# A change to a kernel

A Trainium2 kernel in raw Bass. Each change is traced through the code before it is run; then its result is given, and at the end why.

## The kernel

This version passes the check below. Parts that the changes do not touch are left out, as marked.

~~~python
from contextlib import ExitStack
import numpy as np
import concourse.bass as bass
from concourse import mybir
F32 = mybir.dt.float32
# ... lines 6 to 11 stand in the diff
P = 128
STOP = 99
class Signal:
    def __init__(self, sem, unit, credit):
        self.sem, self.unit, self.credit = sem, unit, credit
    def at(self, count):
        return count * self.unit + self.credit * self.unit
    def again(self, total):
        return Signal(self.sem, self.unit, self.credit + total)
def build(nc, L0_attn_x, L0_attn_W_pe, L0_attn_b_pe, L0_attn_stt_energy, L0_attn_W_fc, L0_attn_gamma,
# ... lines 22 to 25 left out
    NB, L, D = L0_attn_x.shape
    T = NB * L
    NT = T // P
    TPB = L // P
# ... lines 30 to 32 left out
    HG = 4
# ... lines 34 to 38 left out
    with ExitStack() as ctx:
        def sb(name, *shape, dt=F32):
            return ctx.enter_context(nc.sbuf_tensor(name, list(shape), dt))
        def signal(name, unit=1, credit=0):
# ... lines 43 to 48 left out
        bank = [banks[:, i, :] for i in range(8)]
        X = sb("X", P, NT, D)
        XN = sb("XN", P, NT, D)
        ident = sb("ident", P, P)
# ... lines 53 to 67 left out
        ve = sb("ve", P, NT)
        std = sb("std", P, NT)
# ... lines 70 to 73 left out
        rstd = sb("rstd", P, NT)
        shift = sb("shift", P, NT)
        arena = sb("arena", P, 30000)
        def view(at, *shape, dt=None):
            n = int(np.prod(shape))
            v = arena[:, at:at + n]
            if dt is not None:
                v = v.bitcast(dt)
            if len(shape) == 1:
                return v
            names = "abcdef"[:len(shape)]
            return v.rearrange(f"p ({' '.join(names)}) -> p {' '.join(names)}",
                               **{n: s for n, s in zip(names[1:], shape[1:])})
# ... lines 87 to 172 left out
        shift_ready = signal("shift_ready")
# ... lines 174 to 224 left out
        gate_mm = averaged.again(NB)
# ... lines 226 to 231 left out
        HID = L1_attn_ttt_gate.shape[1]
        HC = HID // P
        NH2 = 2 * H
        QK = view(0, NT, 2 * D)
        NE = L1_ffn_W1.shape[0]
        VN = view(2 * T // P * D, NT, D + NE)
        VN_END = 2 * T // P * D + NT * (D + NE)
# ... lines 239 to 265 left out
        folded = ci_turned.again(NB)
        router_x = sb("router_x", P, NT, NE)
        router_b = sb("router_b", P, NE)
# ... lines 269 to 276 left out
        v_biased = h_ready.again(NT)
# ... lines 278 to 287 left out
        waited = signal("waited")
# ... lines 289 to 291 left out
        k_saved = [signal(f"k_saved{s}", 16, credit=1) for s in range(2)]
        kT_saved = [signal(f"kT_saved{s}", 16, credit=1) for s in range(2)]
        qT_saved = [signal(f"qT_saved{s}", 16, credit=1) for s in range(2)]
        STEPS = 2
        LR = 0.1
        NS_A, NS_B, NS_C, NS_ITERS = 3.4445, -4.775, 2.0315, 5
        GRAD_SCALE = 2.0 / (T * D)
        NORM_EPS = 1e-7 / GRAD_SCALE
        Wg_ = sb("ttt_gate_w", P, HID)
        Wv_ = sb("ttt_val_w", P, HID)
        Wp_ = sb("ttt_proj_w", P, HC, D)
        WpT = sb("ttt_proj_wT", P, HID)
# ... lines 304 to 317 stand in the diff
        junk = view(o7 + 8 * HID, HID)
        o7 += 9 * HID
        nsQ, nsM, nsC = (view(o7 + i * 3 * P, 3, P) for i in range(3))
        nsB = view(o7 + 9 * P, 2, 3, P)
        o7 += 15 * P
        NS_K = NS_B / (2 * NS_C)
        NS_E = NS_A - NS_B * NS_B / (4 * NS_C)
        kI = sb("kI", P, P)
        eI = sb("eI", P, P)
        MAT_ORDER = (1, 2, 0)
        gsm = sb("gsm", P, 12, 4)
# ... lines 329 to 334 stand in the diff
               "C", "M", "A_mm", "upd_mm", "upd", "pT_mm", "pT", "ident")}
        wpT_mm = e_inv.again(NB * NG)
        wpT_ready = signal("wpT_ready")
        w_proj = sb("w_proj", P, D + NE)
        b_proj = sb("b_proj", P, D)
        PW = sb("PW", P, HC, D + NE)
# ... lines 341 to 344 left out
        f_h = view(5 * L, 2, HC, L)
# ... lines 346 to 352 left out
        xb_ready = signal("xb_ready")
        x3_ready = signal("x3_ready", credit=2)
        FF = L1_ffn_W1.shape[2]
        TOPK = 2
        ROUTE_PREFIX = 15
        CAP = -(-(12 * T * TOPK) // (10 * NE))
        FCH = FF // P
        CT = -(-CAP // P)
# ... lines 361 to 371 left out
        before = sb("before", P, P)
        REGION = NE * CAP
        ROWS = TOPK * REGION
        RW = D + 3
        FR, ZR = 19, 15
        fill = view(25500, FR, RW)
        zeros = view(25500 + FR * RW, ZR * RW)
# ... lines 379 to 406 left out
        buf_dram = nc.dram_tensor("expert_in_scratch", (ROWS, RW), F32, kind="Internal").ap()
        out_rows_dram = out.rearrange("b t d -> (b t) d")
        rt = {"raw": xT5_mm.again(NB), "lx": xT5_ready.again(NB), "logits": res_ready.again(NB), "apart": logits_shifted,
              "gated": e_exp.again(NB * NG + NT), "step": fp4_step.again(9 + 4 * NB), "prefix_mm": wqT_mm.again(2),
              "choice": x_level.again(2 * NB), "place": nrm_step.again(7 * NB), "scale": unit_ready.again(NB),
              "index": wq_ready.again(5), "ve": ln["ve"].again(8), "inv": ln["std"].again(8),
              "xn": ln["out"].again(3 * NT), "put": q_scaled, "counted": q_ready}
        N_FILLED = 6 + REGION // (P * FR) + 1
        fill_made = signal("fill_made")
        rt_made = signal("rt_made")
        filled = band_in[2].again(HG * NB)
# ... lines 418 to 447 left out
        yo_put = [signal(f"yo_put{s}", 16) for s in range(3)]
# ... lines 449 to 452 left out
        YO_FIRST = 1
# ... lines 454 to 457 left out
        def by_tiles(engine, body):
            body(0, 0)
            body(1, 1)
            with engine.Fori(0, 3) as i:
                for c in range(2, 10):
                    body(8 * i + c, c)
            for n in range(26, NT):
                body(n, n)
# ... lines 466 to 472 left out
        GN_FIRST, LN_FIRST, GN_LAST, LN_LAST, LN3_FIRST, LN3_LAST = range(6)
# ... lines 474 to 492 left out
            v.tensor_scalar(v_e, t1, eps, None, ALU.add).then_inc(ln["ve"].sem, ln["ve"].unit)
# ... lines 494 to 497 left out
            dve.wait_ge(ln["std"].sem, ln["std"].at(CHAIN_OF[r]))
# ... lines 499 to 526 left out
            v.tensor_scalar(v_e, t0, eps, None, ALU.add).then_inc(ln["ve"].sem, ln["ve"].unit)
        def lot_root(act, lot):
            n0, n1 = LOTS[lot]
            act.wait_ge(ln["ve"].sem, ln["ve"].at(3 + lot))
            nc.scalar.activation(std[:, n0:n1], ve[:, n0:n1], ACT.Sqrt).then_inc(ln["std"].sem, ln["std"].unit)
# ... lines 532 to 537 left out
            dve.wait_ge(ln["std"].sem, ln["std"].at(3 + lot))
# ... lines 539 to 564 left out
            act.wait_ge(ln["ve"].sem, ln["ve"].at(CHAIN_OF[r]))
            nc.scalar.activation(std[:, n0:n1], ve[:, n0:n1], ACT.Sqrt).then_inc(ln["std"].sem, ln["std"].unit)
# ... lines 567 to 690 left out
        def by_pairs(engine, count, body):
            with engine.Fori(0, count // 2) as i:
                for s in range(2):
                    body(2 * i + s, s)
            if count % 2:
                body(count - 1, 0)
# ... lines 697 to 699 left out
        def _(sp):
# ... lines 701 to 709 left out
            for half in range(2):
                sp.dma_start(in_rows[NG + half:NG + half + 1], bass.AP(L0_attn_b_pe.tensor, L0_attn_b_pe.offset + half * K, [[0, 1], [0, HG], [1, K]])).then_inc(first_in.sem, first_in.unit)
# ... lines 712 to 734 left out
            def band_load(b, g):
# ... lines 736 to 738 left out
                for j in range(HG):
                    at = j * BL * GW
                    rows_ = band_rows(b, g)[at:at + BL * (GW - 1)].rearrange("(p x) -> p x", p=BL)
                    skewed = bass.AP(rows_.tensor, rows_.offset, [[GW - 1, BL], [1, GW]])
# ... lines 743 to 748 left out
                band_load(b, NG - 1)
                if b == 0:
                    later_consts()
# ... lines 752 to 757 stand in the diff
                    sp.dma_start(kT_l[:, s, :], kT_dram[bass.ds(g, 1)].rearrange("g p t -> (g p) t")).then_inc(k_load[s].sem, k_load[s].unit)
# ... lines 759 to 765 stand in the diff
                        sp.wait_ge(k_saved[g % 2].sem, k_saved[g % 2].at(g // 2 + 1))
                        load_k(g, g % 2)
                    for g in range(NB + 1):
# ... lines 769 to 771 left out
                        if g:
                            save(k_dram, kBs, kB_ready, k_saved, g - 1)
                        if g == 4:
                            sp.wait_ge(kqT_mm.sem, kqT_mm.at(4))
                            saved_k(0)
                            saved_k(1)
                    for g in range(2, NB):
# ... lines 779 to 799 stand in the diff
                sp.dma_start(qT_l[:, s, :], qT_dram[bass.ds(g, 1)].rearrange("g p t -> (g p) t")).then_inc(q_load[s].sem, q_load[s].unit)
            by_pairs(sp, NB, load_q)
            o_v = out.rearrange("b (p c) d -> p b (c d)", c=TPB)
# ... lines 803 to 808 left out
            sp.wait_ge(f_hr.sem, f_hr.at(NB * HC))
            sp.wait_ge(f_o.sem, f_o.at(NB))
            def load_w(e, s):
                sp.wait_ge(ex["y_mm"].sem, ex["y_mm"].at((e - 1) * 3))
                sp.dma_start(W1_l[:, s:s + 1, :], L1_ffn_W1[bass.ds(e, 1)].rearrange("e d f -> d e f")).then_inc(w_load[s].sem, w_load[s].unit)
                sp.dma_start(W2_l[:, s], L1_ffn_W2[bass.ds(e, 1)].rearrange("e (c p) d -> p (e c) d", p=P)).then_inc(w_load[s].sem, w_load[s].unit)
            def load_rows(e, s):
                sp.wait_ge(ex["tr"].sem, ex["tr"].at((e - 1) * 3))
                sp.sem_inc(waited.sem, 1)
                sp.wait_ge(at_ready.sem, at_ready.at(e - 1))
                sp.sem_inc(waited.sem, 1)
                sp.wait_ge(merged.sem, merged.at(e - 1))
                sp.sem_inc(waited.sem, 1)
                full = (CT - 1) * P
                for k, dst in ((0, bn_l), (1, b2_l)):
                    rows = buf_dram[bass.ds(e * CAP + k * REGION, CAP), :]
# ... lines 825 to 846 left out
        def _(pool):
# ... lines 848 to 973 left out
            pool.wait_ge(ln["ve"].sem, ln["ve"].at(3 + LN_LAST))
            pool.tensor_tensor(out=std[:, n0:n1], in0=ve[:, n0:n1], in1=minus_half[:, 0:1].to_broadcast([P, n1 - n0]), op=ALU.pow).then_inc(ln["std"].sem, ln["std"].unit)
# ... lines 976 to 987 left out
            def unit_scaled(g):
# ... lines 989 to 992 left out
                pool.tensor_tensor(out=v, in0=v, in1=heads.rearrange("p (a b) -> p a b", a=TPB).unsqueeze(3).to_broadcast([P, TPB, NH2, HD]), op=ALU.mult).then_inc(unit_ready.sem, unit_ready.unit)
            for g in range(NB):
# ... lines 995 to 1000 left out
                pool.tensor_tensor(out=sum_sq[:, g * TPB * NH2:(g + 1) * TPB * NH2].unsqueeze(2),
# ... lines 1002 to 1004 left out
            unit_scaled(NB - 2)
            for s in range(2):
                pool.wait_ge(k_saved[s].sem, k_saved[s].at(NB // 2))
# ... lines 1008 to 1031 stand in the diff
            def scatter(a):
                pool.indirect_dma_start(
                    out=buf_dram, out_offset=bass.IndirectOffsetOnAxis(ap=put_at[:, a:a + 1], axis=0),
                    in_=XR[:, a // TOPK, :], in_offset=None, bounds_check=last_row, oob_is_err=False).then_inc(scattered.sem, scattered.unit)
            pool.wait_ge(filled.sem, filled.at(N_FILLED))
            GA = TPB * TOPK
            last_row = pool.to_reg(ROWS - 1)
            for g in range(1, NB + 2):
                if g <= NB:
                    pool.wait_ge(rt["ve"].sem, rt["ve"].at(g))
# ... lines 1042 to 1049 left out
            last_token = pool.to_reg(T - 1)
            for e in range(NE):
                s = e % 2
                for q in range(3):
                    pool.wait_ge(yo_put[q].sem, yo_put[q].at(YO_BASE[q] + ISSUED[q] * e))
                for j in range(CT):
                    q, r = j // 4, P if j < CT - 1 else CL
                    pool.wait_ge(y_scaled.sem, y_scaled.at(CT * e + j + 1))
                    pool.indirect_dma_start(
                        out=out_rows_dram, out_offset=bass.IndirectOffsetOnAxis(ap=y_at[0:r, s, j:j + 1], axis=0),
                        in_=yo[0:r, q, j % 4, :], in_offset=None, bounds_check=last_token, oob_is_err=False, compute_op=ALU.add).then_inc(yo_put[q].sem, yo_put[q].unit)
        @block.scalar
        def _(act):
# ... lines 1063 to 1066 left out
            act.wait_ge(shift_ready.sem, shift_ready.at(1))
            def normalised(b):
                if not 0 <= b < NB:
                    return
                if b == FIRST_TILES // TPB:
                    act.wait_ge(shift_ready.sem, shift_ready.at(2))
# ... lines 1073 to 1259 left out
            def turned_back(g):
                act.wait_ge(kB_mm.sem, kB_mm.at(g + 1))
                act.wait_ge(k_saved[g % 2].sem, k_saved[g % 2].at(g // 2))
                nc.scalar.activation(kBs[:, g % 2, :], bank[1][:], ACT.Copy).then_inc(kB_ready.sem, kB_ready.unit)
            normalised5(0)
            xT5_copy(0)
            lot_root(act, LN3_LAST)
# ... lines 1267 to 1279 left out
            def proj_turned(r):
                act.wait_ge(ns["pT_mm"].sem, ns["pT_mm"].at(r))
                nc.scalar.activation(Wp_[:].rearrange("p c d -> p (c d)"), bank[7][:], ACT.Copy).then_inc(ns["pT"].sem, ns["pT"].unit)
            for r in range(STEPS):
                def sigmoid(n, c):
                    N, q = r * NT + n, c % 2
# ... lines 1286 to 1304 stand in the diff
                    act.wait_ge(ns["grad"].sem, ns["grad"].at(3 * r + m + 1))
                    if 3 * r + m:
                        act.wait_ge(ns["sq"].sem, ns["sq"].at(3 * r + m))
# ... lines 1308 to 1310 left out
                if r == 0:
                    act.wait_ge(fold_mm.sem, fold_mm.at(1))
                    nc.scalar.activation(b1_T[:], bank[7][:, 3 * P:3 * P + NE * FCH], ACT.Copy).then_inc(ex["b1"].sem, ex["b1"].unit)
                    nc.scalar.activation(junk[:, 0:2 * P], bank[7][:, 0:2 * P], ACT.Copy).then_inc(folded.sem, folded.unit)
                    act.wait_ge(fold_mm.sem, fold_mm.at(2))
                    nc.scalar.activation(w_proj[:, D:], bank[7][:, 2 * P:2 * P + NE], ACT.Copy).then_inc(folded.sem, folded.unit)
                    nc.scalar.activation(router_b[:], bank[7][:, 2 * P + NE:2 * P + 2 * NE], ACT.Copy).then_inc(folded.sem, folded.unit)
                for it in range(NS_ITERS):
                    z = 3 * ((NS_ITERS - 1) * r + it)
                    if it:
                        for m in range(3):
                            act.wait_ge(ns["M_mm"].sem, ns["M_mm"].at(z - 3 + m + 1))
                            nc.scalar.activation(nsM[:, m, :], bank[m][:, 0:P], ACT.Copy).then_inc(ns["M"].sem, ns["M"].unit)
                nc.scalar.activation(gsm[:, 10, 0:1], ones[:, 0:1], ACT.Sigmoid if r < STEPS - 1 else ACT.Silu)
# ... lines 1325 to 1371 left out
        def _(pe):
            pe.wait_ge(made2.sem, made2.at(1))
            pe.wait_ge(made.sem, made.at(4))
            def turn(b):
# ... lines 1376 to 1543 left out
            for i in range(NB + 4):
                if i < NB:
                    pe.wait_ge(xT5_ready.sem, xT5_ready.at(i + 1))
                    for j in range(TPB):
                        if j == TPB - 1 and i + 1 < NB:
                            xT5_transposes(i + 1)
                        if i:
                            pe.wait_ge(v_biased.sem, v_biased.at((i - 1) * TPB + j + 1))
# ... lines 1552 to 1556 left out
            pe.wait_ge(v_biased.sem, v_biased.at(NT))
            pe.wait_ge(kB_ready.sem, kB_ready.at(NB))
            pe.wait_ge(qT_ready.sem, qT_ready.at(NB))
            def mm(out_, lhsT, rhs, start=True, stop=True):
                return nc.tensor.matmul(out_, lhsT, rhs, start=start, stop=stop)
            for r in range(STEPS):
                def slot(c):
                    return (c // TPB) % 2, c % TPB
                def hidden_a(n, c):
                    N, (s, j) = r * NT + n, slot(c)
                    pe.wait_ge(tt["s"].sem, tt["s"].at(N))
# ... lines 1568 to 1575 stand in the diff
                    mm(bank[6][:], k_l[:, s, j, :], t_da[:, c % 2, :], start=c == 0, stop=n is NT - 1).then_inc(tt["gG"].sem, tt["gG"].unit)
                def grad_val(n, c):
                    s, j = slot(c)
# ... lines 1579 to 1616 stand in the diff
                    if isinstance(n, int):
                        pe.wait_ge(k_load[s].sem, k_load[s].at(NB * r + 2 * (n // (2 * TPB)) + 2))
                    else:
                        pe.wait_ge(k_load[s].sem, k_load[s].at(NB * r + 2 * (c // (2 * TPB)) + 2 + loop_i(n, c) * 2))
                def loop_i(n, c):
                    return iteration[0]
                group_loaded(0, 0)
                if r:
                    pe.wait_ge(ns["upd"].sem, ns["upd"].at(3 * r - 2))
                hidden_a(0, 0)
# ... lines 1627 to 1632 stand in the diff
                    pe.wait_ge(ex["b1"].sem, ex["b1"].at(1))
# ... lines 1634 to 1639 stand in the diff
                with pe.Fori(0, 3) as i:
                    iteration[0] = i
                    for c in range(2, 10):
                        tile_(8 * i + c, c)
                for n in range(26, NT):
                    tile_(n, n)
                grad_gate(NT - 1, NT - 1)
                grad_val(NT - 1, NT - 1)
                pe.wait_ge(tt["db"].sem, tt["db"].at((r + 1) * NT))
                for m in range(3):
                    pe.wait_ge(ns["grad"].sem, ns["grad"].at(3 * r + m + 1))
                    for c in range(HC):
                        t = nc.tensor.transpose(bank[1 + m][:, c * P:(c + 1) * P], GR[:, m, c * P:(c + 1) * P], ident[:])
# ... lines 1653 to 1655 left out
                mm(bank[0][:, 0:3], ones[:], gsm[:, 0, 0:3]).then_inc(ns["ssum"].sem, ns["ssum"].unit)
                for m in range(3):
                    pe.wait_ge(ns["gT"].sem, ns["gT"].at(3 * r + m + 1))
                    pe.wait_ge(ns["grad"].sem, ns["grad"].at(3 * r + 3))
                    for c in range(HC):
                        t = mm(bank[4 + m][:, 0:P], GT[:, m, c, :], GT[:, m, c, :], start=c == 0, stop=c == HC - 1)
                    t.then_inc(ns["gram_mm"].sem, ns["gram_mm"].unit)
                if r == 0:
                    for i in range(2):
                        pe.wait_ge(yo_put[i].sem, yo_put[i].at(YO_FIRST))
                    nc.tensor.transpose(bank[7][:, 3 * P:3 * P + NE * FCH], b1_n[:], ident[0:NE * FCH, 0:NE * FCH])
                    nc.tensor.transpose(bank[7][:, 0:P], w_proj[:, 0:D], ident[:])
                    nc.tensor.transpose(bank[7][:, P:2 * P], b_proj[:], ident[:]).then_inc(fold_mm.sem, fold_mm.unit)
                    pe.wait_ge(folded.sem, folded.at(1))
                    mm(bank[7][:, 2 * P:2 * P + NE], junk[:, 0:P], w_router)
                    mm(bank[7][:, 2 * P + NE:2 * P + 2 * NE], junk[:, P:2 * P], w_router).then_inc(fold_mm.sem, fold_mm.unit)
                for it in range(NS_ITERS):
                    z, y = 3 * (NS_ITERS * r + it), 3 * ((NS_ITERS - 1) * r + it)
                    for m in range(3):
                        pe.wait_ge(ns["Q"].sem, ns["Q"].at(z + m + 1))
                        mm(bank[4 + m][:, 0:P], nsQ[:, m, :], nsQ[:, m, :]).then_inc(ns["Q2"].sem, ns["Q2"].unit)
                    if it < NS_ITERS - 1:
                        for m in range(3):
                            pe.wait_ge(ns["B"].sem, ns["B"].at(z + m + 1))
                            mm(bank[4 + m][:, P:2 * P], nsQ[:, m, :], nsB[:, it % 2, m, :]).then_inc(ns["C_mm"].sem, ns["C_mm"].unit)
# ... lines 1681 to 1795 left out
        def _(dve):
# ... lines 1797 to 1975 left out
            def bias_qkv(g):
                for j in range(TPB):
# ... lines 1978 to 1980 left out
                    nc.vector.tensor_tensor(VN[:, n, :], bank[2 + j][:, 2 * D:3 * D + NE], b_qkv[:, 2 * D:3 * D + NE], ALU.add).then_inc(v_biased.sem, v_biased.unit)
            def unit(g):
                heads = sum_sq[:, g * TPB * NH2:(g + 1) * TPB * NH2]
                root, m0, r0, squared, off, r_sq = (nrm[:, g % 2, k, :] for k in range(6))
                dve.wait_ge(root_ready.sem, root_ready.at(g + 1))
                nc.vector.tensor_tensor(m0, root, root_least[:, 0:1].to_broadcast([P, TPB * NH2]), ALU.add).then_inc(nrm_step.sem, nrm_step.unit)
                nc.vector.tensor_tensor(squared, root, root, ALU.mult).then_inc(nrm_step.sem, nrm_step.unit)
                dve.wait_ge(nrm_step.sem, nrm_step.at(7 * g + 2))
                nc.vector.reciprocal(r0, m0).then_inc(nrm_step.sem, nrm_step.unit)
                nc.vector.tensor_tensor(off, heads, squared, ALU.subtract).then_inc(nrm_step.sem, nrm_step.unit)
                dve.wait_ge(nrm_step.sem, nrm_step.at(7 * g + 4))
                nc.vector.tensor_tensor(r_sq, r0, r0, ALU.mult).then_inc(nrm_step.sem, nrm_step.unit)
# ... lines 1993 to 1995 left out
                nc.vector.scalar_tensor_tensor(heads, m0, 1.0, r0, ALU.add, ALU.mult).then_inc(nrm_step.sem, nrm_step.unit)
# ... lines 1997 to 2002 left out
                nc.vector.tensor_tensor(v, v, heads.rearrange("p (a b) -> p a b", a=TPB).unsqueeze(3).to_broadcast([P, TPB, NH2, HD]), ALU.mult).then_inc(unit_ready.sem, unit_ready.unit)
# ... lines 2004 to 2007 left out
                if i >= 2:
                    unit(i - 2)
            dve.wait_ge(kT_ready.sem, kT_ready.at(NB))
# ... lines 2011 to 2048 stand in the diff
                for m in range(3):
                    dve.wait_ge(ns["gT_mm"].sem, ns["gT_mm"].at(3 * r + m + 1))
                    nc.vector.tensor_copy(GT[:, m].rearrange("p c k -> p (c k)"), bank[1 + m][:]).then_inc(ns["gT"].sem, ns["gT"].unit)
# ... lines 2052 to 2069 left out
                if r == 0:
                    dve.wait_ge(ns["ident"].sem, ns["ident"].at(1))
                for m in range(3):
                    dve.wait_ge(ns["gram_mm"].sem, ns["gram_mm"].at(3 * r + m + 1))
                    nc.vector.scalar_tensor_tensor(out=nsQ[:, m, :], in0=bank[4 + m][:, 0:P], scalar=gsm[:, 8, m:m + 1], in1=kI[:], op0=ALU.mult, op1=ALU.add).then_inc(ns["Q"].sem, ns["Q"].unit)
                for it in range(NS_ITERS):
                    z, y = 3 * (NS_ITERS * r + it), 3 * ((NS_ITERS - 1) * r + it)
                    for m in range(3):
                        dve.wait_ge(ns["Q2"].sem, ns["Q2"].at(z + m + 1))
                        nc.vector.scalar_tensor_tensor(out=nsB[:, it % 2, m, :], in0=bank[4 + m][:, 0:P], scalar=NS_C, in1=eI[:], op0=ALU.mult, op1=ALU.add).then_inc(ns["B"].sem, ns["B"].unit)
                    if it < NS_ITERS - 1:
                        for m in range(3):
                            dve.wait_ge(ns["C_mm"].sem, ns["C_mm"].at(y + m + 1))
                            nc.vector.scalar_tensor_tensor(out=nsC[:, m, :], in0=nsB[:, it % 2, m, :], scalar=-NS_K, in1=bank[4 + m][:, P:2 * P], op0=ALU.mult, op1=ALU.add).then_inc(ns["C"].sem, ns["C"].unit)
                        for m in range(3):
                            dve.wait_ge(ns["A_mm"].sem, ns["A_mm"].at(y + m + 1))
                            TT(nsQ[:, m, :], bank[4 + m][:, 3 * P:4 * P], kI[:], ALU.add).then_inc(ns["Q"].sem, ns["Q"].unit)
# ... lines 2087 to 2099 left out
                    dve.wait_ge(rt["lx"].sem, rt["lx"].at(3))
# ... lines 2101 to 2115 left out
                TT(powers[:, 0, :], gs[:, 5, :], gs[:, 6, :], ALU.add).then_inc(rt["ve"].sem, rt["ve"].unit)
# ... lines 2117 to 2250 left out
            def expert(e, i, s, last=False):
                full, rest = slice(0, CT - 1), slice(CT - 1, CT)
# ... lines 2253 to 2323 left out
~~~

## The check

Each version is built for the chip and then run in the instruction-level simulator with its race detector on. The run must end, and the outputs must be finite and agree with the reference within bounds. A version can fail by a data race, a semaphore race, a deadlock, NaN or inf, wrong values, a read of memory that it has not written, or a refusal by the build. The simulator fills memory that was never written with NaN and refuses most reads of bytes that still belong to an earlier tile. The race detector takes semaphore waits and drains, with what follows from them, as order. Queue order serves between TensorE's matmuls and transposes, except in the row-tile case below; on another engine it does not order a compute instruction's write after an earlier compute instruction's read, whatever the distance. It also counts as data races, when nothing orders them, two engines on one PSUM bank and 32-partition quadrant, reads included; two matmuls from different row tiles of one tiling mode into one bank and quadrant; and two Pool instructions in which different Q7 cores both read or both write the same 16 partitions, the cores being counted from each operand's start partition. A wait on an engine's compute instruction covers its earlier compute instructions. Most reads of SBUF or PSUM bytes last written under another tensor's name are refused, padding included.

## Change 1, to the kernel above

~~~diff
--- before.py
+++ after.py
@@ -6,6 +6,7 @@
 I32 = mybir.dt.int32
 BF16 = mybir.dt.bfloat16
 U32 = mybir.dt.uint32
+U16 = mybir.dt.uint16
 ALU = mybir.AluOpType
 ACT = mybir.ActivationFunctionType
 AX = mybir.AxisListType
@@ -304,14 +305,20 @@
         o6 = VN_END
         kT_l = view(0, 2, L)
         k_l = view(2 * L, 2, TPB, P)
-        t_sig, t_s, t_u, t_w = (view(4 * L + i * 2 * HID, 2, HID) for i in range(4))
+        t_sig = view(4 * L, 2, HID)
+        t_s = view(4 * L + 2 * HID, 4, HID)
+        t_u = view(4 * L + 6 * HID, HID)
+        t_w = view(4 * L + 7 * HID, HID)
+        h_halves = view(4 * L + 8 * HID, 2, HID)
+        hT_halves = view(4 * L + 10 * HID, 2, HID)
+        assert 4 * L + 12 * HID <= 2 * T // P * D
         hT = view(VN_END, 2, HID)
         t_da = view(VN_END + 2 * HID, 2, HID)
         t_db = view(VN_END + 4 * HID, 2, HID)
-        t_h = view(VN_END + 6 * HID, 2, HID)
-        t_dp = view(VN_END + 8 * HID, 2, D)
-        t_dpT = view(VN_END + 8 * HID + 2 * D, 2, D)
-        o7 = VN_END + 8 * HID + 4 * D
+        t_h = view(VN_END + 6 * HID, 4, HID)
+        t_dp = view(VN_END + 10 * HID, 2, D)
+        t_dpT = view(VN_END + 10 * HID + 2 * D, 2, D)
+        o7 = VN_END + 10 * HID + 4 * D
         t_m = view(o7, 2, HID)
         GR = view(o7 + 2 * HID, 3, HID)
         GT = view(o7 + 5 * HID, 3, HC, P)
@@ -329,6 +336,8 @@
         assert o7 <= 30000, o7
         tt = {k: signal(f"ttt_{k}", credit=5) for k in
               ("a", "sig", "s", "b", "h", "hT_mm", "hT", "pred", "dp", "dpT_mm", "dpT", "dh", "u", "w", "m", "da", "db", "gP", "gG", "gV")}
+        h_split = gate_mm.again(NT)
+        h_turned = k_saved[0].again(NB // 2)
         k_load = [signal(f"k_load{s}", 16) for s in range(2)]
         ns = {k: signal(f"ns_{k}") for k in
               ("grad", "sq", "ssum", "root", "small", "inv", "gT_mm", "gT", "gram_mm", "Q", "Q2", "B", "C_mm", "M_mm",
@@ -752,6 +761,21 @@
             def save(dram, staged, ready, saved, g):
                 sp.wait_ge(ready.sem, ready.at(g + 1))
                 sp.dma_start(dram[g:g + 1].rearrange("g p t -> (g p) t"), staged[:, g % 2, :]).then_inc(saved[g % 2].sem, saved[g % 2].unit)
+            def fill_rows():
+                sp.wait_ge(fill_made.sem, fill_made.at(4))
+                n_filled = 0
+                for r0 in range(0, REGION // (P * ZR) * P * ZR, P * ZR):
+                    sp.dma_start(buf_dram[r0:r0 + P * ZR, :].rearrange("(p r) w -> p (r w)", p=P), zeros[:, 0:ZR * RW]).then_inc(filled.sem, filled.unit)
+                    n_filled += 1
+                rest = REGION % (P * ZR)
+                sp.dma_start(buf_dram[REGION - rest:REGION, :].rearrange("(p r) w -> p (r w)", r=2), zeros[0:rest // 2, 0:2 * RW]).then_inc(filled.sem, filled.unit)
+                n_filled += 1
+                for r0 in range(REGION, REGION + REGION // (P * FR) * P * FR, P * FR):
+                    sp.dma_start(buf_dram[r0:r0 + P * FR, :].rearrange("(p r) w -> p (r w)", p=P), fill.rearrange("p r w -> p (r w)")).then_inc(filled.sem, filled.unit)
+                    n_filled += 1
+                rest = REGION % (P * FR)
+                sp.dma_start(buf_dram[ROWS - rest:, :], fill[0:rest, 0, :]).then_inc(filled.sem, filled.unit)
+                assert rest <= P and n_filled + 1 == N_FILLED
             for r in range(STEPS):
                 def load_k(g, s):
                     sp.wait_ge(tt["b"].sem, tt["b"].at(r * NT + (g - 1) * TPB))
@@ -759,7 +783,10 @@
                     sp.wait_ge(tt["gV"].sem, tt["gV"].at(r * NT + (g - 1) * TPB))
                     sp.dma_start(k_l[:, s].rearrange("p c d -> p (c d)"), k_dram[bass.ds(g, 1)].rearrange("g p t -> (g p) t")).then_inc(k_load[s].sem, k_load[s].unit)
                 if r:
-                    by_pairs(sp, NB, load_k)
+                    for g in range(NB):
+                        load_k(g, g % 2)
+                        if g == 1:
+                            fill_rows()
                 else:
                     def saved_k(g):
                         sp.wait_ge(kT_saved[g % 2].sem, kT_saved[g % 2].at(g // 2 + 1))
@@ -779,21 +806,6 @@
                         saved_k(g)
                     for s in range(2):
                         sp.wait_ge(qT_saved[s].sem, qT_saved[s].at(NB // 2))
-                if r == 0:
-                    sp.wait_ge(fill_made.sem, fill_made.at(3))
-                    n_filled = 0
-                    for r0 in range(0, REGION // (P * ZR) * P * ZR, P * ZR):
-                        sp.dma_start(buf_dram[r0:r0 + P * ZR, :].rearrange("(p r) w -> p (r w)", p=P), zeros[:, 0:ZR * RW]).then_inc(filled.sem, filled.unit)
-                        n_filled += 1
-                    rest = REGION % (P * ZR)
-                    sp.dma_start(buf_dram[REGION - rest:REGION, :].rearrange("(p r) w -> p (r w)", r=2), zeros[0:rest // 2, 0:2 * RW]).then_inc(filled.sem, filled.unit)
-                    n_filled += 1
-                    for r0 in range(REGION, REGION + REGION // (P * FR) * P * FR, P * FR):
-                        sp.dma_start(buf_dram[r0:r0 + P * FR, :].rearrange("(p r) w -> p (r w)", p=P), fill.rearrange("p r w -> p (r w)")).then_inc(filled.sem, filled.unit)
-                        n_filled += 1
-                    rest = REGION % (P * FR)
-                    sp.dma_start(buf_dram[ROWS - rest:, :], fill[0:rest, 0, :]).then_inc(filled.sem, filled.unit)
-                    assert rest <= P and n_filled + 1 == N_FILLED
             sp.wait_ge(tt["gV"].sem, tt["gV"].at(STEPS * NT))
             def load_q(g, s):
                 sp.wait_ge(f_ab.sem, f_ab.at((g - 1) * HC))
@@ -1008,24 +1020,50 @@
                 pool.wait_ge(kT_saved[s].sem, kT_saved[s].at(NB // 2))
                 pool.wait_ge(qT_saved[s].sem, qT_saved[s].at(NB // 2))
             pool.wait_ge(nrm_step.sem, nrm_step.at(7 * NB))
-            pool.wait_ge(yo_put[1].sem, yo_put[1].at(YO_FIRST))
-            with pool.Fori(0, NB) as g:
-                pool.tensor_tensor(out=X[:, bass.ds(g * TPB, TPB), :], in0=X[:, bass.ds(g * TPB, TPB), :],
-                                               in1=b_proj[:].unsqueeze(1).to_broadcast([P, TPB, D]), op=ALU.add).then_inc(xb_ready.sem, xb_ready.unit)
-            pool.memset(fill[:, :, 0:D], 0.0).then_inc(fill_made.sem, fill_made.unit)
-            pool.memset(fill[:, :, D + 1:], 0.0)
-            pool.iota(fill[:, :, D], [[0, FR]], base=T, channel_multiplier=0, allow_small_or_imprecise_dtypes=True).then_inc(fill_made.sem, fill_made.unit)
-            pool.memset(zeros, 0.0).then_inc(fill_made.sem, fill_made.unit)
-            pool.tensor_scalar(eI[:], ident[:], NS_E, None, ALU.mult)
-            pool.tensor_scalar(kI[:], ident[:], NS_K, None, ALU.mult).then_inc(ns["ident"].sem, ns["ident"].unit)
-            pool.wait_ge(shift_ready.sem, shift_ready.at(3 + LN3_LAST))
-            pool.wait_ge(v_biased.sem, v_biased.at(NT))
-            pool.tensor_tensor(out=std[:], in0=ve[:], in1=rstd[:], op=ALU.mult).then_inc(rt["lx"].sem, rt["lx"].unit)
-            pool.wait_ge(rt["lx"].sem, rt["lx"].at(1))
-            pool.tensor_tensor(out=router_x[:], in0=VN[:, :, D:], in1=std[:].unsqueeze(2).to_broadcast([P, NT, NE]), op=ALU.mult).then_inc(rt["lx"].sem, rt["lx"].unit)
-            pool.wait_ge(rt["lx"].sem, rt["lx"].at(2))
-            pool.wait_ge(folded.sem, folded.at(3))
-            pool.tensor_tensor(out=router_x[:], in0=router_x[:], in1=router_b[:].unsqueeze(1).to_broadcast([P, NT, NE]), op=ALU.add).then_inc(rt["lx"].sem, rt["lx"].unit)
+            def bias_added(g):
+                pool.tensor_tensor(out=X[:, g * TPB:(g + 1) * TPB, :], in0=X[:, g * TPB:(g + 1) * TPB, :],
+                                   in1=b_proj[:].unsqueeze(1).to_broadcast([P, TPB, D]), op=ALU.add).then_inc(xb_ready.sem, xb_ready.unit)
+            def between_tiles(r, n):
+                if r == 0:
+                    if n == 26:
+                        pool.memset(fill[:, 0:10, :], 0.0).then_inc(fill_made.sem, fill_made.unit)
+                    elif n == 27:
+                        pool.memset(fill[:, 10:FR, :], 0.0).then_inc(fill_made.sem, fill_made.unit)
+                    elif n == 28:
+                        pool.wait_ge(fill_made.sem, fill_made.at(2))
+                        pool.iota(fill[:, :, D], [[0, FR]], base=T, channel_multiplier=0, allow_small_or_imprecise_dtypes=True).then_inc(fill_made.sem, fill_made.unit)
+                        pool.tensor_scalar(eI[:], ident[:], NS_E, None, ALU.mult)
+                        pool.tensor_scalar(kI[:], ident[:], NS_K, None, ALU.mult).then_inc(ns["ident"].sem, ns["ident"].unit)
+                    elif n == 29:
+                        pool.memset(zeros, 0.0).then_inc(fill_made.sem, fill_made.unit)
+                elif n >= 26:
+                    bias_added(n - 26)
+            for r in range(STEPS):
+                def split(n, c):
+                    if isinstance(n, int) and n < 2:
+                        return
+                    N, turned_ = r * NT + n, r * (NT - 2) + n - 2
+                    pool.wait_ge(h_turned.sem, h_turned.at(turned_ + 1 - 2))
+                    pool.sem_inc(waited.sem, 1)
+                    pool.wait_ge(tt["h"].sem, tt["h"].at(N + 1))
+                    pool.sem_inc(waited.sem, 1)
+                    pool.tensor_copy(h_halves[:, c % 2, :].bitcast(U16).rearrange("p (u k) -> p u k", u=2),
+                                     t_h[:, c % 4, :].bitcast(U16).rearrange("p (k u) -> p u k", u=2)).then_inc(h_split.sem, h_split.unit)
+                    if isinstance(n, int):
+                        between_tiles(r, n)
+                by_tiles(pool, split)
+                if r == 0:
+                    pool.wait_ge(shift_ready.sem, shift_ready.at(3 + LN3_LAST))
+                    pool.wait_ge(v_biased.sem, v_biased.at(NT))
+                    pool.wait_ge(yo_put[1].sem, yo_put[1].at(YO_FIRST))
+                    pool.tensor_tensor(out=std[:], in0=ve[:], in1=rstd[:], op=ALU.mult).then_inc(rt["lx"].sem, rt["lx"].unit)
+                    pool.wait_ge(rt["lx"].sem, rt["lx"].at(1))
+                    pool.tensor_tensor(out=router_x[:], in0=VN[:, :, D:], in1=std[:].unsqueeze(2).to_broadcast([P, NT, NE]), op=ALU.mult).then_inc(rt["lx"].sem, rt["lx"].unit)
+                    pool.wait_ge(rt["lx"].sem, rt["lx"].at(2))
+                    pool.wait_ge(folded.sem, folded.at(3))
+                    pool.tensor_tensor(out=router_x[:], in0=router_x[:], in1=router_b[:].unsqueeze(1).to_broadcast([P, NT, NE]), op=ALU.add).then_inc(rt["lx"].sem, rt["lx"].unit)
+            bias_added(6)
+            bias_added(7)
             pool.wait_ge(ns["upd"].sem, ns["upd"].at(3 * STEPS))
             pool.iota(XR[:, :, D], [[L, NB], [1, TPB]], base=0, channel_multiplier=TPB, allow_small_or_imprecise_dtypes=True).then_inc(ns["ident"].sem, ns["ident"].unit)
             pool.wait_ge(ns["ident"].sem, ns["ident"].at(2))
@@ -1286,19 +1324,47 @@
                     act.wait_ge(tt["a"].sem, tt["a"].at(N + 1))
                     act.wait_ge(tt["w"].sem, tt["w"].at(N + 1 - 2))
                     nc.scalar.activation(t_sig[:, q, :], bank[0][:], ACT.Sigmoid).then_inc(tt["sig"].sem, tt["sig"].unit)
-                def tile_(n, c):
+                def turn_halves(n, c):
+                    act.wait_ge(h_split.sem, h_split.at(r * (NT - 2) + n - 1))
+                    act.sem_inc(waited.sem, 1)
+                    act.wait_ge(tt["hT"].sem, tt["hT"].at(r * NT + n + 1 - 2))
+                    act.sem_inc(waited.sem, 1)
+                    act.dma_start_transpose(hT_halves[:, c % 2, :].bitcast(BF16).rearrange("p (b t) -> p b t", t=P),
+                                            h_halves[:, c % 2, :].bitcast(BF16)).then_inc(h_turned.sem, h_turned.unit)
+                def halves_joined(n, c):
+                    act.wait_ge(h_turned.sem, h_turned.at(r * (NT - 2) + n - 1))
+                    act.wait_ge(tt["pred"].sem, tt["pred"].at(r * NT + n + 1 - 2))
+                    nc.scalar.activation(hT[:, c % 2, :].bitcast(U16).rearrange("p (k u) -> p u k", u=2),
+                                         hT_halves[:, c % 2, :].bitcast(U16).rearrange("p (u k) -> p u k", u=2), ACT.Copy).then_inc(tt["hT"].sem, tt["hT"].unit)
+                def first_turned(n):
+                    N = r * NT + n
+                    act.wait_ge(tt["hT_mm"].sem, tt["hT_mm"].at(2 * r + n + 1))
+                    act.wait_ge(tt["pred"].sem, tt["pred"].at(N + 1 - 2))
+                    nc.scalar.activation(hT[:, n, :], bank[4][:], ACT.Copy).then_inc(tt["hT"].sem, tt["hT"].unit)
+                def residual_turned(n, c):
                     N, q = r * NT + n, c % 2
-                    act.wait_ge(tt["hT_mm"].sem, tt["hT_mm"].at(N + 1))
-                    act.wait_ge(tt["pred"].sem, tt["pred"].at(N + 1 - 2))
-                    nc.scalar.activation(hT[:, q, :], bank[2][:], ACT.Copy).then_inc(tt["hT"].sem, tt["hT"].unit)
-                    if not (isinstance(n, int) and n == NT - 1):
-                        sigmoid(n + 1, c + 1)
                     act.wait_ge(tt["dpT_mm"].sem, tt["dpT_mm"].at(N + 1))
                     act.wait_ge(tt["dh"].sem, tt["dh"].at(N + 1 - 2))
                     nc.scalar.activation(t_dpT[:, q, :], bank[3][:, P:2 * P], ACT.Copy).then_inc(tt["dpT"].sem, tt["dpT"].unit)
+                def tile_(n, c):
+                    if isinstance(n, int) and n == 0:
+                        residual_turned(n, c)
+                        sigmoid(n + 2, c + 2)
+                        return
+                    turn = not (isinstance(n, int) and n == NT - 1)
+                    if turn:
+                        turn_halves(n + 1, c + 1)
+                    if not (isinstance(n, int) and n >= NT - 2):
+                        sigmoid(n + 2, c + 2)
+                    residual_turned(n, c)
+                    if turn:
+                        halves_joined(n + 1, c + 1)
                 sigmoid(0, 0)
                 if r:
                     proj_turned(r)
+                sigmoid(1, 1)
+                first_turned(0)
+                first_turned(1)
                 by_tiles(act, tile_)
                 nc.scalar.activation(gsm[:, 10, 0:1], ones[:, 0:1], ACT.Sqrt)
                 for m in range(3):
@@ -1568,8 +1634,8 @@
                     mm(bank[0][:], kT_l[:, s, j * P:(j + 1) * P], Wg_[:]).then_inc(tt["a"].sem, tt["a"].unit)
                 def hidden_b(n, c):
                     N, (s, j) = r * NT + n, slot(c)
-                    pe.wait_ge(tt["m"].sem, tt["m"].at(N))
-                    mm(bank[1][:], kT_l[:, s, j * P:(j + 1) * P], Wv_[:]).then_inc(tt["b"].sem, tt["b"].unit)
+                    pe.wait_ge(tt["m"].sem, tt["m"].at(N - 1))
+                    mm(bank[1 + c % 2][:], kT_l[:, s, j * P:(j + 1) * P], Wv_[:]).then_inc(tt["b"].sem, tt["b"].unit)
                 def grad_gate(n, c):
                     s, j = slot(c)
                     pe.wait_ge(tt["da"].sem, tt["da"].at(r * NT + n + 1))
@@ -1579,38 +1645,50 @@
                     pe.wait_ge(tt["db"].sem, tt["db"].at(r * NT + n + 1))
                     mm(bank[7][:], k_l[:, s, j, :], t_db[:, c % 2, :], start=c == 0, stop=n is NT - 1).then_inc(tt["gV"].sem, tt["gV"].unit)
                 def grad_proj(n, c):
-                    mm(bank[5][:], t_dp[:, c % 2, :], t_h[:, c % 2, :], start=c == 0, stop=n is NT - 1).then_inc(tt["gP"].sem, tt["gP"].unit)
-                def tile_(n, c):
+                    mm(bank[5][:], t_dp[:, c % 2, :], t_h[:, c % 4, :], start=c == 0, stop=n is NT - 1).then_inc(tt["gP"].sem, tt["gP"].unit)
+                def first_transposes(n):
+                    pe.wait_ge(tt["h"].sem, tt["h"].at(r * NT + n + 1))
+                    pe.wait_ge(tt["hT"].sem, tt["hT"].at(r * NT + n))
+                    for x in range(HC):
+                        t = nc.tensor.transpose(bank[4][:, x * P:(x + 1) * P], t_h[:, n, x * P:(x + 1) * P], ident[:])
+                    t.then_inc(tt["hT_mm"].sem, tt["hT_mm"].unit)
+                def predict(n, c):
                     N, q = r * NT + n, c % 2
-                    pe.wait_ge(tt["h"].sem, tt["h"].at(N + 1))
-                    pe.wait_ge(tt["hT"].sem, tt["hT"].at(N))
-                    for x in range(HC):
-                        t = nc.tensor.transpose(bank[2][:, x * P:(x + 1) * P], t_h[:, q, x * P:(x + 1) * P], ident[:])
-                    t.then_inc(tt["hT_mm"].sem, tt["hT_mm"].unit)
-                    if c:
-                        grad_gate(n - 1, c - 1)
-                    last = isinstance(n, int) and n == NT - 1
-                    if not last:
-                        if (c + 1) % TPB == 0:
-                            group_loaded(n + 1, c + 1)
-                        hidden_a(n + 1, c + 1)
                     pe.wait_ge(tt["hT"].sem, tt["hT"].at(N + 1))
                     pe.wait_ge(tt["dp"].sem, tt["dp"].at(N))
-                    if r and c == 0:
-                        pe.wait_ge(ns["pT"].sem, ns["pT"].at(r))
                     for x in range(HC):
                         t = mm(bank[3][:, 0:P], hT[:, q, x * P:(x + 1) * P], Wp_[:, x, :], start=x == 0, stop=x == HC - 1)
                     t.then_inc(tt["pred"].sem, tt["pred"].unit)
-                    if c:
-                        grad_val(n - 1, c - 1)
+                def turn_residual(n, c):
+                    N, q = r * NT + n, c % 2
                     pe.wait_ge(tt["dp"].sem, tt["dp"].at(N + 1))
                     pe.wait_ge(tt["dpT"].sem, tt["dpT"].at(N))
                     nc.tensor.transpose(bank[3][:, P:2 * P], t_dp[:, q, :], ident[:]).then_inc(tt["dpT_mm"].sem, tt["dpT_mm"].unit)
-                    if not last:
-                        hidden_b(n + 1, c + 1)
+                def grad_hidden(n, c):
+                    N, q = r * NT + n, c % 2
                     pe.wait_ge(tt["dpT"].sem, tt["dpT"].at(N + 1))
                     pe.wait_ge(tt["db"].sem, tt["db"].at(N))
+                    pe.wait_ge(tt["hT"].sem, tt["hT"].at(r * NT + 2))
                     mm(bank[4][:], t_dpT[:, q, :], WpT[:]).then_inc(tt["dh"].sem, tt["dh"].unit)
+                def tile_(n, c):
+                    ahead = not (isinstance(n, int) and n >= NT - 2)
+                    if isinstance(n, int) and n == 0:
+                        predict(n, c)
+                        first_transposes(1)
+                        turn_residual(n, c)
+                        hidden_a(n + 2, c + 2)
+                    else:
+                        if ahead:
+                            if (c + 2) % TPB == 0:
+                                group_loaded(n + 2, c + 2)
+                            hidden_a(n + 2, c + 2)
+                        grad_gate(n - 1, c - 1)
+                        predict(n, c)
+                        grad_val(n - 1, c - 1)
+                        turn_residual(n, c)
+                    if ahead:
+                        hidden_b(n + 2, c + 2)
+                    grad_hidden(n, c)
                     grad_proj(n, c)
                 def group_loaded(n, c):
                     s = (c // TPB) % 2
@@ -1627,6 +1705,7 @@
                 if r:
                     pe.wait_ge(ns["upd"].sem, ns["upd"].at(3 * r - 1))
                 hidden_b(0, 0)
+                hidden_b(1, 1)
                 if r:
                     pe.wait_ge(ns["upd"].sem, ns["upd"].at(3 * r))
                     pe.wait_ge(folded.sem, folded.at(3))
@@ -1634,6 +1713,10 @@
                     for c in range(HC):
                         t = nc.tensor.transpose(bank[7][:, c * P:(c + 1) * P], WpT[:, c * P:(c + 1) * P], ident[:])
                     t.then_inc(ns["pT_mm"].sem, ns["pT_mm"].unit)
+                hidden_a(1, 1)
+                first_transposes(0)
+                if r:
+                    pe.wait_ge(ns["pT"].sem, ns["pT"].at(r))
                 tile_(0, 0)
                 tile_(1, 1)
                 iteration = [None]
@@ -2011,38 +2094,75 @@
             dve.wait_ge(qT_ready.sem, qT_ready.at(NB))
             TT = nc.vector.tensor_tensor
             for r in range(STEPS):
-                def last_da(n, c):
+                def silu_of(n, c):
+                    N = r * NT + n
+                    dve.wait_ge(tt["sig"].sem, tt["sig"].at(N + 1))
+                    TT(t_s[:, c % 4, :], bank[0][:], t_sig[:, c % 2, :], ALU.mult).then_inc(tt["s"].sem, tt["s"].unit)
+                def hidden_of(n, c):
+                    N = r * NT + n
+                    dve.wait_ge(tt["b"].sem, tt["b"].at(N + 1))
+                    dve.wait_ge(tt["s"].sem, tt["s"].at(N + 1))
+                    dve.wait_ge(tt["gP"].sem, tt["gP"].at(N - 3))
+                    TT(t_h[:, c % 4, :], t_s[:, c % 4, :], bank[1 + c % 2][:], ALU.mult).then_inc(tt["h"].sem, tt["h"].unit)
+                def slope_u(n, c):
+                    N = r * NT + n
+                    dve.wait_ge(tt["s"].sem, tt["s"].at(N + 1))
+                    nc.vector.scalar_tensor_tensor(out=t_u, in0=t_sig[:, c % 2, :], scalar=-1.0, in1=t_s[:, c % 4, :],
+                                                   op0=ALU.add, op1=ALU.mult).then_inc(tt["u"].sem, tt["u"].unit)
+                def slope_w(n, c):
+                    N = r * NT + n
+                    dve.wait_ge(tt["u"].sem, tt["u"].at(N + 1))
+                    TT(t_w, t_sig[:, c % 2, :], t_u, ALU.subtract).then_inc(tt["w"].sem, tt["w"].unit)
+                def slope_m(n, c):
+                    N = r * NT + n
+                    dve.wait_ge(tt["w"].sem, tt["w"].at(N + 1))
+                    dve.wait_ge(tt["b"].sem, tt["b"].at(N + 1))
+                    TT(t_m[:, c % 2, :], t_w, bank[1 + c % 2][:], ALU.mult).then_inc(tt["m"].sem, tt["m"].unit)
+                def residual_of(n, c):
+                    N, q = r * NT + n, c % 2
+                    dve.wait_ge(tt["pred"].sem, tt["pred"].at(N + 1))
+                    TT(t_dp[:, q:q + 1, :], bank[3][:, 0:P].unsqueeze(1), VN[:, bass.ds(n, 1), 0:D], ALU.subtract).then_inc(tt["dp"].sem, tt["dp"].unit)
+                def gradients_of(n, c):
                     N, q = r * NT + n, c % 2
                     dve.wait_ge(tt["dh"].sem, tt["dh"].at(N + 1))
                     dve.wait_ge(tt["gG"].sem, tt["gG"].at(N - 1))
                     dve.wait_ge(tt["m"].sem, tt["m"].at(N + 1))
                     TT(t_da[:, q, :], bank[4][:], t_m[:, q, :], ALU.mult).then_inc(tt["da"].sem, tt["da"].unit)
-                def last_db(n, c):
-                    N, q = r * NT + n, c % 2
                     dve.wait_ge(tt["gV"].sem, tt["gV"].at(N - 1))
-                    TT(t_db[:, q, :], bank[4][:], t_s[:, q, :], ALU.mult).then_inc(tt["db"].sem, tt["db"].unit)
+                    TT(t_db[:, q, :], bank[4][:], t_s[:, c % 4, :], ALU.mult).then_inc(tt["db"].sem, tt["db"].unit)
                 def tile_(n, c):
-                    N, q = r * NT + n, c % 2
-                    dve.wait_ge(tt["sig"].sem, tt["sig"].at(N + 1))
-                    TT(t_s[:, q, :], bank[0][:], t_sig[:, q, :], ALU.mult).then_inc(tt["s"].sem, tt["s"].unit)
-                    dve.wait_ge(tt["b"].sem, tt["b"].at(N + 1))
-                    dve.wait_ge(tt["s"].sem, tt["s"].at(N + 1))
-                    dve.wait_ge(tt["gP"].sem, tt["gP"].at(N - 1))
-                    TT(t_h[:, q, :], t_s[:, q, :], bank[1][:], ALU.mult).then_inc(tt["h"].sem, tt["h"].unit)
-                    if c:
-                        last_da(n - 1, c - 1)
-                        last_db(n - 1, c - 1)
-                    nc.vector.scalar_tensor_tensor(out=t_u[:, q, :], in0=t_sig[:, q, :], scalar=-1.0, in1=t_s[:, q, :],
-                                                              op0=ALU.add, op1=ALU.mult).then_inc(tt["u"].sem, tt["u"].unit)
-                    dve.wait_ge(tt["u"].sem, tt["u"].at(N + 1))
-                    TT(t_w[:, q, :], t_sig[:, q, :], t_u[:, q, :], ALU.subtract).then_inc(tt["w"].sem, tt["w"].unit)
-                    dve.wait_ge(tt["w"].sem, tt["w"].at(N + 1))
-                    TT(t_m[:, q, :], t_w[:, q, :], bank[1][:], ALU.mult).then_inc(tt["m"].sem, tt["m"].unit)
-                    dve.wait_ge(tt["pred"].sem, tt["pred"].at(N + 1))
-                    TT(t_dp[:, q:q + 1, :], bank[3][:, 0:P].unsqueeze(1), VN[:, bass.ds(n, 1), 0:D], ALU.subtract).then_inc(tt["dp"].sem, tt["dp"].unit)
+                    if isinstance(n, int) and n == 0:
+                        silu_of(2, 2)
+                        hidden_of(2, 2)
+                        gradients_of(0, 0)
+                        slope_u(1, 1)
+                        slope_w(1, 1)
+                        slope_m(1, 1)
+                        return
+                    ahead = not (isinstance(n, int) and n >= NT - 2)
+                    if ahead:
+                        silu_of(n + 2, c + 2)
+                    residual_of(n, c)
+                    if isinstance(n, int) and n == 1:
+                        slope_u(2, 2)
+                        slope_w(2, 2)
+                        slope_m(2, 2)
+                    if ahead:
+                        slope_u(n + 2, c + 2)
+                        slope_w(n + 2, c + 2)
+                        hidden_of(n + 2, c + 2)
+                    gradients_of(n, c)
+                    if ahead:
+                        slope_m(n + 2, c + 2)
+                silu_of(0, 0)
+                hidden_of(0, 0)
+                slope_u(0, 0)
+                silu_of(1, 1)
+                hidden_of(1, 1)
+                residual_of(0, 0)
+                slope_w(0, 0)
+                slope_m(0, 0)
                 by_tiles(dve, tile_)
-                last_da(NT - 1, NT - 1)
-                last_db(NT - 1, NT - 1)
                 for m, sg_ in enumerate(("gP", "gG", "gV")):
                     dve.wait_ge(tt[sg_].sem, tt[sg_].at((r + 1) * NT))
                     nc.vector.tensor_copy(GR[:, m, :], bank[5 + m][:]).then_inc(ns["grad"].sem, ns["grad"].unit)
~~~

### Trace

1. Hunks in order.
 - A `U16` alias.
 - Arena layout: `t_sig` 2 slots, `t_s` 4, `t_u` 1, `t_w` 1, new `h_halves` and `hT_halves`, `t_h` 4; `t_m` stays `view(o7, 2, HID)` and `o7` moves by 2*HID.
 - `h_split` reuses the `gate_mm` semaphore, `h_turned` reuses `k_saved[0]`.
 - SP: the `fill_rows` DMAs move into r = 1 after g = 1, waiting `fill_made` 4.
 - Pool: `X` bias, fill memsets and `kI`/`eI` move among tiles; `split` de-interleaves `t_h` halves.
 - Act: DMA transpose of the halves, `halves_joined` into `hT`, sigmoid two tiles ahead.
 - PE: hidden products two ahead, `hidden_b` on banks 1 and 2, transposes for tiles 0 and 1 only, on bank 4.
 - DVE: the tile body is split into stages, two tiles ahead.

2. Arena. The shapes are partly unseen, but NT = 32 follows from 26 + 6 tiles, so T = 4096. TPB = 4 and NB = 8 agree with `bias_added(0..7)`, L = 512; `t_dp` transposes give D = 128, and bank width gives HID = 512. The new assert reads 2048 + 6144 = 8192 <= 2*32*128 = 8192, an exact fit. `o7` grows by 1024 floats; with NE = 8 taken as an example it ends near 24704, below `fill` at 25500. The lines after `o7 += 15 * P` are partly left out, so this is not a full total.

3. Is the U16 path legal and exact? `h_halves` takes plane u of each fp32 word. The DMA transpose works on 2-byte elements with 128 partitions, into SBUF, from the Act queue, all of which the Trainium skill's DMA page asks for. Each 128-column block becomes a block, so the low planes of the four blocks are followed by the high planes. `halves_joined` writes k = 0..511 at stride two halves. A 16-bit integer passes through fp32 unharmed. Values close.

4. Do the turn counts match? For n = 2, r = 0, `turned_` = 0, Pool waits `h_turned.at(-1)`, which lies below the base. The 16-unit credit and earlier completed saves cover it. Act waits `h_split.at(1)` for n = 2, the first copy. For n = 31 that is 30, the thirtieth. For r = 1, n = 2, the wait is 31. Each transpose is joined before the next is issued (`halves_joined(n + 1)` waits `h_turned`), so two DMAs never share a partial count of this semaphore.

5. Slots of the halves. `h_halves[c % 2]` is rewritten for n after `turned_ - 1` transposes, that is, after that of n - 2. `hT_halves` is rewritten after `tt["hT"].at(n' - 1)`, the join of n' - 2. Both are closed by those waits.

6. Start-up: does it hang? PE issues a(0), b(0), b(1), a(1), transposes 0, then predict 0, transposes 1. `hidden_a(1)` needs s(0), which DVE gives first. `first_turned(0)` and `first_turned(1)` wait `hT_mm` 1 and 2, both reachable; predict(0) needs only hT 1. DVE's `residual_of(0)` needs pred 1, and its `silu_of(2)` needs sig 3. Act gives that after `residual_turned(0)`, which needs dp 1. No cycle.
 Middle tile n = 10: `hidden_a(12)` needs s of 11, made in DVE tile 9; `turn_halves(11)` needs h of 11, also made in tile 9; predict(10) needs the join at the end of Act tile 9. Tile 31 has no look-ahead. No cycle there.

7. `t_s` with four slots: `silu_of(n + 2)` overwrites the value read by `t_db` of n - 2 on the same engine. It waits sig(n + 2), hence a(n + 2). PE had issued `grad_hidden(n - 1)` earlier, after `db.at(N)` for n - 1, which covers db of n - 2. Ordered. Single `t_u`: `slope_u(n + 2)` waits s of n + 2, whose increment follows `slope_w(n + 1)`. In tile 1, `slope_u(3)` comes after `slope_m(2)`, which waited w of tile 2. Ordered. Single `t_w`: `slope_w(n + 2)` waits u of n + 2, issued after `slope_m(n + 1)`. Ordered.

8. `t_sig[n % 2]`: `sigmoid(n + 2)` waits `w.at(n + 1)`, which is `slope_w(n)` done, after `silu_of(n)` and `slope_u(n)` too. Closed. Banks 1 and 2: `hidden_b(n + 2)` waits `m.at(n + 1)`, the last reader of n. Closed.

9. `t_m` with two slots. DVE ends a tile with `gradients_of(n, c)` and then `slope_m(n + 2, c + 2)`. The first has `TT(t_da[:, q, :], bank[4][:], t_m[:, q, :], ALU.mult)`, a read of slot n % 2. The second has `TT(t_m[:, c % 2, :], t_w, bank[1 + c % 2][:], ALU.mult)`, a write of slot (n + 2) % 2, the same bytes. Does a wait stand between them? Three candidates:
 - `gV.at(N - 1)` before `t_db`: for n = 1 that is count 0; for n = 10, `grad_val(8)`, issued by PE in tile 9. Neither follows da(n).
 - `w.at(n + 3)`: incremented by `slope_w(n + 2)`, issued on DVE before `gradients_of(n)`. It does not cover the later read.
 - `b.at(n + 3)`: PE issues `hidden_b(n + 2)` before `grad_hidden(n)`, while the read waits for dh of n. So b comes before the read can even start.
 The first occurrence is tile 1: `t_da(1)` reads slot 1, `slope_m(3)` writes slot 1 with waits w 4 and b 4, neither of which depends on da 2. Only DVE queue order stands between them, and the check does not accept it for a write after an earlier read.

10. Could tile 0 or the special case show it earlier? `slope_m(1)` writes slot 1 after `t_da(0)` read slot 0: different bytes. `slope_m(2)` in tile 1 follows `residual_of(1)`, which waits pred 2; PE issued `grad_gate(0)` before predict(1), after `da.at(1)`. Ordered. The old body wrote the slot of tile n only after `t_da` of n - 1 in the other slot, with sig and pred waits in between; the new placement loses that spacing.

11. Remaining places. `t_h` is rewritten for n + 4 after `gP.at` covering n, and `grad_proj(n)` follows predict(n), which follows Pool's copy and the transpose, so Pool's read is covered. `fill_made` 4 comes from n = 26 to 29 of r = 0, before SP needs it in r = 1. `bias_added` runs after the `yo_put[1]` wait that moved into r = 0. The earlier users of `gate_mm` are left out.

12. The count, layout and liveness checks closed. The write to `t_m` by `slope_m(n + 2)` against the read by `t_da(n)` has no covering wait in any tile from 1 to 29, on every schedule. The forecast is a data race on `t_m`, first met at tile 1 of step 0.

Verdict before the run: it fails with a data race (chance of passing: 7 in 100).

### Result

The version produced NaN or inf.

~~~text
NonfiniteError: arena has 264 nan elements, 0.201416015625%
~~~

## Trying a fix

The message names `arena`, 264 NaN elements and 0.201416015625%. That share makes the checked operand 131072 elements, or 128 partitions of 1024: one slot of `h_halves`, HID = 512 words seen as halves. `act.dma_start_transpose` reads it with `.bitcast(BF16)`. Half of those elements, 65536, are low halves of fp32 words. A nearly uniform pattern has an all-ones bf16 exponent and a nonzero fraction once in about 258, so about 254 are expected. Valid `t_h` words thus appear as NaN. Step 3 checked the moves but not this dtype. A repair must carry the same bits as 2-byte integers, so both transpose operands become `U16`, as in the copies on either side. Separately, `slope_m` lacks the wait that step 9 found missing, and the patch supplies it.

~~~diff
--- before.py
+++ after.py
@@ -1330,6 +1330,6 @@
                     act.wait_ge(tt["hT"].sem, tt["hT"].at(r * NT + n + 1 - 2))
                     act.sem_inc(waited.sem, 1)
-                    act.dma_start_transpose(hT_halves[:, c % 2, :].bitcast(BF16).rearrange("p (b t) -> p b t", t=P),
-                                            h_halves[:, c % 2, :].bitcast(BF16)).then_inc(h_turned.sem, h_turned.unit)
+                    act.dma_start_transpose(hT_halves[:, c % 2, :].bitcast(U16).rearrange("p (b t) -> p b t", t=P),
+                                            h_halves[:, c % 2, :].bitcast(U16)).then_inc(h_turned.sem, h_turned.unit)
                 def halves_joined(n, c):
                     act.wait_ge(h_turned.sem, h_turned.at(r * (NT - 2) + n - 1))
@@ -2118,4 +2118,5 @@
                     dve.wait_ge(tt["w"].sem, tt["w"].at(N + 1))
                     dve.wait_ge(tt["b"].sem, tt["b"].at(N + 1))
+                    dve.wait_ge(tt["da"].sem, tt["da"].at(N - 1))
                     TT(t_m[:, c % 2, :], t_w, bank[1 + c % 2][:], ALU.mult).then_inc(tt["m"].sem, tt["m"].unit)
                 def residual_of(n, c):
~~~

Integer halves have no NaN pattern, and their width, addresses and counts stay the same. The wait `da.at(N - 1)` counts the read of tile n - 2, issued earlier on the same engine, so it orders the rewrite of `t_m` and cannot close a cycle. The main risk is that the build takes only 2-byte float dtypes in the DMA transpose. A second is a race over reused arena bytes or banks at the step boundary, where lines are left out. Chance of passing: 62 in 100.

The patched version passed the check.

The pass confirms that the `U16` operands are accepted and that the outputs agree. For the NaN, the patch only quiets the check: the same bytes move as before. The wait in `slope_m` adds real order, but no run tested either hunk alone, so the race of step 9 is not proven by a run. The patched version was not run on a chip. Nothing of the change is given up.

## Why change 1 failed

The deciding rule is the check's list of failures, which has "NaN or inf"; it was applied to an operand on the way, in the dtype of the view through which it is read (here `.bitcast(BF16)`), and not to an output. Before the change no step cut the hidden values into halves: TensorE transposed `t_h` as whole fp32 words. As integers the halves have no NaN, so there is nothing to report; the hidden values themselves need not have been wrong.

For `t_m` the rule is that queue order on the Vector engine does not order a write after an earlier read. The old body kept a wait on `sig` and `pred` between the two.

On a chip. The first fault is likely harmless there: the Trainium skill's DMA page describes the X-bar as reordering 2-byte data, with no arithmetic, and the next reader views U16. That is not run. The page lists bf16 and fp16 as the dtypes; whether U16 is taken on a chip is also not run.

The trace in hindsight. Step 3 went wrong. It said "The DMA transpose works on 2-byte elements" and "Values close", checking width and placement but not the dtype on the operand. It took a move that keeps every bit to be safe from a NaN check, although `.bitcast(BF16)` stood beside `.bitcast(U16)` in `split` and `halves_joined`. It also overstated one requirement: the DMA page asks for a multiple of 16 partitions, which 128 meets, and not for 128.

Step 9's race stands by the printed rules, though the run did not report it.

Step 12 ranked wrongly by leaving the NaN out. `slope_m(3)` comes after `silu_of(3)`, which needs `sigmoid(3)`, and Act issues the first transpose before that sigmoid.

To carry over. When a change splits fp32 words into 16-bit halves and moves them, check the dtype of the view through which every operand is read, not only its width. Low halves viewed as bf16 can contain NaN patterns that a finite-value check reports, even if the move keeps every bit.
